# A change to a kernel

A Trainium2 kernel in raw Bass. Each change is traced through the code before it is run; then its result is given, and at the end why.

## The inputs

From the reference program:

~~~python
kernel_name = 'mk_conv_attn_hybrid_d2_conv_nchw256_58ef96'
~~~

The reference program's inputs, by name, type and shape:

~~~text
x: float32 [2, 256, 64, 64]
L0_conv_qw: float32 [64, 16, 3, 3]
L0_conv_kw: float32 [64, 16, 3, 3]
L0_conv_vw: float32 [64, 16, 3, 3]
L0_conv_c1w: float32 [64, 64, 1, 1]
L0_conv_c1b: float32 [64]
L0_conv_gnw: float32 [64]
L0_conv_gnb: float32 [64]
L1_attn_in_proj_w: float32 [2, 1024, 256]
L1_attn_conv_w: float32 [2, 512, 4]
L1_attn_conv_b: float32 [2, 512]
L1_attn_x_proj_w: float32 [2, 48, 512]
L1_attn_dt_proj_w: float32 [2, 512, 16]
L1_attn_dt_proj_b: float32 [2, 512]
L1_attn_A_log: float32 [2, 512, 16]
L1_attn_Dp: float32 [2, 512]
L1_attn_out_proj_w: float32 [2, 256, 512]
L1_attn_ln_g: float32 [256]
L1_attn_ln_b: float32 [256]
L1_attn_w1: float32 [512, 256]
L1_attn_b1: float32 [512]
L1_attn_w2: float32 [256, 512]
L1_attn_b2: float32 [256]
L1_ffn_gate_w: float32 [256, 8]
L1_ffn_gate_b: float32 [8]
L1_ffn_w1: float32 [8, 256, 1024]
L1_ffn_b1: float32 [8, 1024]
L1_ffn_w2: float32 [8, 1024, 256]
L1_ffn_b2: float32 [8, 256]
~~~

## The kernel

This version passes the check below. Parts that the changes do not touch are left out, as marked.

~~~python
import concourse.bass as bass
from concourse import mybir
from contextlib import ExitStack
F32 = mybir.dt.float32
BF16 = mybir.dt.bfloat16
U32 = mybir.dt.uint32
I32 = mybir.dt.int32
ALU = mybir.AluOpType
ACT = mybir.ActivationFunctionType
AX = mybir.AxisListType
ds = bass.ds
P = 128
B, C, IMG = 2, 256, 64
L = IMG * IMG
HEADS = 8
DH = 64
PAIRS = HEADS // 2
PAD = IMG + 2
CH = 512
NCH = L // CH
QT = L // P
EXPERTS = 8
CAP = 1280
GN_EPS = 1e-5
FLT_MAX = 3.4028234663852886e38
ONE = 1
def scratch(nc, name, shape, dt=F32):
    return nc.dram_tensor(name, shape, dt, kind="Internal").ap()
def stand(eng, sem):
    eng.sem_inc(sem, 1)
# ... lines 31 to 53 left out
def conv_phase(nc, ctx, ident, x, qw, kw, vw, c1w, c1b, gnw, gnb, q_full, k_full, v_split):
    def sb(name, shape, dt=F32):
        return ctx.enter_context(nc.sbuf_tensor(name, shape, dt))
# ... lines 57 to 62 left out
    ximg = sb("ximg", [P, L])
    xpads = [sb(f"xpad{j}", [P, PAD, PAD]) for j in range(2)]
    gated = sb("gated", [P, L])
    kimg = sb("kimg", [P, L])
    vparts = sb("v_parts", [P, 2, QT, 2 * DH], BF16)
# ... lines 68 to 77 left out
    ps_g = ctx.enter_context(nc.psum_tensor("ps_g", [P, 2], F32))
    ps_k = ctx.enter_context(nc.psum_tensor("ps_k", [P, 2, CH], F32))
    ps_q = ctx.enter_context(nc.psum_tensor("ps_q", [P, 2 * IMG], F32))
    ps_c = ctx.enter_context(nc.psum_tensor("ps_c", [P, 2 * IMG], F32))
    ps_v = ctx.enter_context(nc.psum_tensor("ps_v", [P, 2, CH], F32))
# ... lines 83 to 95 left out
    q_ready = sem("q_ready")
# ... lines 97 to 100 left out
    def pairs(eng, step):
        with eng.Fori(0, PAIRS // 2 - 1) as h:
# ... lines 103 to 107 left out
    with nc.Block() as block:
# ... lines 109 to 122 left out
        def _(sp):
# ... lines 124 to 132 left out
            for h in range(2):
                rows = slice(DH * h, DH * h + DH)
                sp.dma_start(wc1[rows, rows], c1w).then_inc(w_ready, 16)
                for j, v in enumerate((c1b, gnw, gnb)):
                    sp.dma_start(vecs[rows, j:j + 1], v.unsqueeze(1)).then_inc(w_ready, 16)
                n += 4
            assert n == N_CONV_W
            def step(i, b, last):
# ... lines 141 to 151 left out
                sp.wait_ge(q_ready, ONE + i + 1)
# ... lines 153 to 159 left out
        def _(pe):
# ... lines 161 to 164 left out
            def step(i, b, last_pair):
# ... lines 166 to 187 left out
                for c in range(NCH + 1):
# ... lines 189 to 204 left out
                    if c:
                        pe.wait_ge(vc_ready, ONE + i * NCH + c)
                        pe.wait_ge(v2_ready, ONE + i * NCH + c)
                        for k in range(4):
                            last = pe.transpose(ps_v[:, (c - 1) % 2, k * P:(k + 1) * P],
                                                vc[:, (c - 1) % 2, k * P:(k + 1) * P], ident[:, :])
# ... lines 211 to 215 left out
        def _(act):
            act.wait_ge(zeroed, ONE + ZEROED)
            def normalize(i, b, first=False):
                act.wait_ge(var_ready, ONE + i + 1)
                act.activation(col[:, 0:1], grp[:, 1:2], ACT.Sqrt, scale=-1.0, bias=eps[:, 0:1]).then_inc(std_ready, 1)
# ... lines 221 to 224 left out
                act.activation(inner[b], image(ximg), ACT.Identity, scale=col[:, 1:2], bias=col[:, 2:3]).then_inc(xn_ready, 1)
            def step(i, b, last_pair):
                act.wait_ge(k_stored, ONE + i * 16)
                for c in range(NCH):
                    cs = slice(c * CH, (c + 1) * CH)
                    act.wait_ge(k_summed, ONE + i * NCH + c + 1)
                    act.activation(kimg[:, cs], ps_k[:, c % 2, :], ACT.Copy).then_inc(k_ready, 1)
                act.wait_ge(q_summed, ONE + i + 1)
                act.activation(cat[:, :], ps_q[:, :], ACT.Copy, scale=1.0 / IMG).then_inc(cat_ready, 1)
                act.wait_ge(v_stored, ONE + i * 16)
                for c in range(NCH + 1):
                    if c < NCH:
                        act.wait_ge(v_summed, ONE + i * NCH + c + 1)
                        act.wait_ge(v_turned, ONE + i * NCH + c + 1)
                        act.activation(vc[:, c % 2, :], ps_k[:, c % 2, :], ACT.Copy).then_inc(vc_ready, 1)
                    if c:
                        g = c - 1
                        act.wait_ge(v_turned, ONE + i * NCH + c + 2)
                        act.activation(vparts[:, :, 4 * g:4 * g + 4, 0:DH],
                                       ps_v[:, g % 2, :].rearrange("p (t h c) -> p h t c", t=4, h=2),
                                       ACT.Copy).then_inc(v1_ready, 1)
# ... lines 246 to 253 left out
                act.activation(gated[:, :], gated[:, :], ACT.Identity, scale=col[:, 5:6], bias=col[:, 6:7]).then_inc(q_ready, 1)
# ... lines 255 to 258 left out
        def _(dve):
# ... lines 260 to 263 left out
            class Links:
                def __init__(s, turn):
                    s.turn, s.n = turn, 0
                def __call__(s, ins):
                    s.n += 1
                    ins.then_inc(dve_step, 1)
                    dve.wait_ge(dve_step, ONE + s.turn * STEPS + s.n)
# ... lines 271 to 277 left out
            def group_norm(link, i):
# ... lines 279 to 288 left out
                dve.tensor_tensor(grp[:, 1:2], col[:, 7:8], grp[:, 1:2], ALU.subtract).then_inc(var_ready, 1)
# ... lines 290 to 292 left out
            def sums(link, i, b, first=False):
# ... lines 294 to 298 left out
                for d, edge in ((0, IMG), (2, 1)):
                    dve.tensor_tensor(colsum[:, d, 1:IMG + 1], colsum[:, 1, 1:IMG + 1], xpads[b][:, edge, 1:IMG + 1], ALU.subtract)
                    dve.tensor_tensor(rowsum[:, d, 1:IMG + 1], rowsum[:, 1, 1:IMG + 1], xpads[b][:, 1:IMG + 1, edge],
                                      ALU.subtract).then_inc(sums_ready, 1)
            def step(i, b, last_pair):
# ... lines 304 to 307 left out
                for g in range(TILE_GROUPS):
                    dve.wait_ge(v1_ready, ONE + i * TILE_GROUPS + g + 1)
                    dve.tensor_tensor(vparts[:, :, 4 * g:4 * g + 4, DH:2 * DH],
                                      ps_v[:, g % 2, :].rearrange("p (t h c) -> p h t c", t=4, h=2),
                                      vparts[:, :, 4 * g:4 * g + 4, 0:DH], ALU.subtract).then_inc(v2_ready, 1)
# ... lines 313 to 324 left out
                        dve.bn_aggr(mv[:, :], stats[:, :, :].rearrange("p a b -> p (a b)")).then_inc(var2_ready, 1)
                dve.wait_ge(std2_ready, ONE + i + 1)
                link(dve.reciprocal(col[:, 4:5], col[:, 3:4]))
                link(dve.tensor_tensor(col[:, 5:6], col[:, 4:5], vecs[:, 1:2], ALU.mult))
                link(dve.tensor_tensor(col[:, 7:8], mv[:, 0:1], col[:, 5:6], ALU.mult))
                dve.tensor_tensor(col[:, 6:7], vecs[:, 2:3], col[:, 7:8], ALU.subtract).then_inc(qaff_ready, 1)
                link.end()
            link = Links(0)
            group_norm(link, 0)
            sums(link, 0, 0, True)
            dve.wait_ge(w_ready, ONE + 16 * N_CONV_W)
            link.end()
            pairs(dve, step)
def attention_phase(nc, ctx, ident, q_full, k_full, v_split, attn_out):
    def sb(name, shape, dt=F32):
        return ctx.enter_context(nc.sbuf_tensor(name, shape, dt))
    sem, start_semaphores = phase_semaphores(nc, ctx, "")
    qf = [sb(f"q_head{j}", [P, L]) for j in range(2)]
    kf = [sb(f"k_head{j}", [P, 4, CH]) for j in range(2)]
# ... lines 344 to 371 stand in the diff
            s.h, s.j, s.hp, s.t, s.u = h, j, hp, t, u
            s.g = h * QT + t
            s.before, s.after = not (first and opening), not (last and closing)
            s.j2 = 1 - j if isinstance(t, int) and t >= QT - 2 else j
            s.jb = 1 - j if first else j
            s.tb = QT - 1 if first else t - 1
            s.ja = 1 - j if last else j
            s.next_head = last
            s.hpa = hp + j
            s.q_next_head = isinstance(t, int) and t >= QT - 2
            s.q_after = not (closing and s.q_next_head)
            s.oh_again = isinstance(t, int) and t == 1 and not opening and not (isinstance(hp, int) and hp == 0)
    def tiles(eng, h, j, hp, step, opening, closing):
        step(Tile(h, j, hp, 0, 0, opening, closing, first=True))
        step(Tile(h, j, hp, 1, 1, opening, closing))
        with eng.Fori(1, QT // 2 - 1) as it:
            for u in range(2):
                step(Tile(h, j, hp, it * 2 + u, u, opening, closing))
        step(Tile(h, j, hp, QT - 2, 0, opening, closing))
        step(Tile(h, j, hp, QT - 1, 1, opening, closing, last=True))
    def heads(eng, step):
        tiles(eng, 0, 0, 0, step, True, False)
        tiles(eng, 1, 1, 0, step, False, False)
        with eng.Fori(1, HEADS // 2 - 1) as hp:
            for j in range(2):
# ... lines 397 to 409 stand in the diff
        def _(sp):
            def load(h, j):
                rows = ds(h * DH, DH)
                for half in range(2):
                    part = slice(DH * half, DH * half + DH)
                    sp.dma_start(kf[j][part], k_full[rows, :].rearrange("d (c two n) -> d two c n", two=2, n=CH)[:, half]).then_inc(loaded[j], 16)
                    sp.dma_start(qf[j][part], q_full[rows, :]).then_inc(loaded[j], 16)
                sp.dma_start(vv[j][:, :, :].rearrange("p t c -> p (t c)"), v_split[h]).then_inc(loaded[j], 16)
            def store(h, j):
                sp.wait_ge(o_ready, ONE + (h + 1) * QT + 2)
                sp.dma_start(attn_out[h], oh[:, j, :, :].rearrange("p t c -> p (t c)")).then_inc(o_stored, 16)
            load(0, 0)
            load(1, 1)
            with sp.Fori(1, HEADS // 2) as hp:
                for j in range(2):
                    store(hp * 2 + j - 2, j)
                    load(hp * 2 + j, j)
            store(HEADS - 2, 0)
            store(HEADS - 1, 1)
            sp.wait_ge(o_stored, ONE + 16 * HEADS)
# ... lines 430 to 482 stand in the diff
        def _(act):
            def exps(g, u, c):
                if c == 0:
                    act.wait_ge(max_ready, ONE + g + 1)
# ... lines 487 to 517 stand in the diff
                    stand(pool, stood)
# ... lines 519 to 532 stand in the diff
            heads(pool, step)
# ... lines 534 to 587 stand in the diff
    def sb(name, shape, dt=F32):
        return ctx.enter_context(nc.sbuf_tensor(name, shape, dt))
    sem, start_semaphores = phase_semaphores(nc, ctx, "")
    xin = sb("tk_x", [P, 2, 2, CH])
    oin = sb("tk_o", [P, 2, 4, 4 * DH])
    tt = sb("tk_t", [P, 2, 4, C])
    nt = sb("tk_n", [P, 2, 4, C])
    ut = sb("tk_u", [P, 2, 2, CH])
    stats, mv = sb("tk_stats", [P, 4, 6]), sb("tk_mv", [P, 4, 2])
    std, rstd, eps = sb("tk_std", [P, 4]), sb("tk_rstd", [P, 4]), sb("tk_eps", [P, 1])
    ps_x = ctx.enter_context(nc.psum_tensor("tk_ps_x", [P, 2, 2, CH], F32))
    ps_u = ctx.enter_context(nc.psum_tensor("tk_ps_u", [P, 2, 2, CH], F32))
    eps_ready = sem("tk_eps_ready")
    in_loaded = [sem(f"tk_in_loaded{j}") for j in range(2)]
    x_turned, t_ready, stats_step, var_ready, std_ready = (sem(f"tk_{n}") for n in ("x_turned", "t_ready", "stats_step", "var_ready", "std_ready"))
    n_ready, u_turned, u_ready, stood = (sem(f"tk_{n}") for n in ("n_ready", "u_turned", "u_ready", "stood"))
    stored = [sem(f"tk_stored{j}") for j in range(2)]
    N = B * NCH
    def chunks(eng, body):
        with eng.Fori(0, B) as b:
            with eng.Fori(0, NCH // 2) as h:
# ... lines 609 to 611 left out
    with nc.Block() as block:
        @block.sync
        def _(sp):
            def body(n, j, b, c):
                sp.wait_ge(t_ready, ONE + n * 2 + 2)
                stand(sp, stood)
                sp.dma_start(xin[:, j, :, :], x[ds(b * C, C), ds(c * CH, CH)].rearrange("(k p) l -> p k l", p=P)).then_inc(in_loaded[j], 16)
                sp.dma_start(oin[:, j, :, :], attn_out[ds(b * 4, 4), :, ds(c * 4 * DH, 4 * DH)].rearrange("g p n -> p g n")).then_inc(in_loaded[j], 16)
# ... lines 620 to 623 left out
        def _(pe):
            def turn_x(n, j, loads):
                pe.wait_ge(in_loaded[j], ONE + loads * 32)
                pe.wait_ge(t_ready, ONE + n * 2 + 2)
                for t in range(4):
                    for k in range(2):
                        last = pe.transpose(ps_x[:, j, t // 2, (t % 2) * C + k * P:(t % 2) * C + (k + 1) * P],
                                            xin[:, j, k, t * P:(t + 1) * P], ident[:, :])
                last.then_inc(x_turned, 1)
            def turn_u(n, j):
                pe.wait_ge(n_ready, ONE + n + 1)
                pe.wait_ge(u_ready, ONE + n)
                for t in range(4):
                    for k in range(2):
                        last = pe.transpose(ps_u[:, j, k, t * P:(t + 1) * P], nt[:, j, t, k * P:(k + 1) * P], ident[:, :])
# ... lines 639 to 648 left out
        def _(act):
            def body(n, j, b, c):
                act.wait_ge(var_ready, ONE + n + 1)
                act.activation(std[:, :], mv[:, :, 1], ACT.Sqrt, bias=eps[:, 0:1]).then_inc(std_ready, 1)
                act.wait_ge(t_ready, ONE + n * 2 + 6)
# ... lines 654 to 657 left out
                act.activation(ut[:, j, :, :], ps_u[:, j, :, :], ACT.Copy).then_inc(u_ready, 1)
# ... lines 659 to 664 left out
        def _(dve):
            def body(n, j, b, c):
                dve.wait_ge(x_turned, ONE + n + 1)
                dve.wait_ge(stored[j], ONE + b * (16 * NCH) + (c - j) * 16)
                for h in range(2):
                    o = oin[:, j, :, :].rearrange("p g (t c) -> p t g c", t=4)[:, 2 * h:2 * h + 2]
                    dve.tensor_tensor(tt[:, j, 2 * h:2 * h + 2, :].rearrange("p t (g c) -> p t g c", g=4),
                                      ps_x[:, j, h, :].rearrange("p (t g c) -> p t g c", t=2, g=4), o, ALU.add).then_inc(t_ready, 1)
                dve.wait_ge(t_ready, ONE + n * 2 + 6)
# ... lines 674 to 685 left out
                for t in range(4):
                    last = dve.tensor_scalar(nt[:, j, t, :], tt[:, j, t, :], mv[:, t, 0:1], rstd[:, t:t + 1],
                                             ALU.subtract, ALU.mult)
                last.then_inc(n_ready, 1)
            dve.memset(eps[:, :], GN_EPS).then_inc(eps_ready, 1)
            for t, v in ((t_ready, 4), (u_turned, 1), (u_ready, 1)):
                dve.sem_inc(t, v)
            chunks(dve, body)
def mamba_phase(nc, ctx, ident, w, u1, m_dirs):
    def sb(name, shape, dt=F32):
        return ctx.enter_context(nc.sbuf_tensor(name, shape, dt))
    sem, start_semaphores = phase_semaphores(nc, ctx, "mb_")
    N = B * NCH
    K = 4
    HK = K // 2
    S = 16
# ... lines 702 to 705 left out
    RING = 8
# ... lines 707 to 729 left out
    hh = sb("hh", [P, RING, HK, CH])
# ... lines 731 to 733 left out
    ps_p = ctx.enter_context(nc.psum_tensor("mb_ps_p", [P, 2, CH], F32))
    ps_c = ctx.enter_context(nc.psum_tensor("mb_ps_c", [P, CH], F32))
    ps_da = ctx.enter_context(nc.psum_tensor("mb_ps_da", [P, 3, CH], F32))
    ps_y = ctx.enter_context(nc.psum_tensor("mb_ps_y", [P, HK, CH], F32))
# ... lines 738 to 791 left out
    def after():
# ... lines 793 to 797 left out
    def run(eng, begin, step, end):
# ... lines 799 to 801 left out
        with eng.Fori(1, N - 1) as n:
# ... lines 803 to 805 left out
        last = Step(N - 1, 1, front=False, later=False)
        last.use0 -= USES - len(order(True, True, False))
        last.parity = last.use0 % 2
        step(last)
        end(after())
# ... lines 811 to 818 left out
    def half(h):
        return slice(HK * h, HK * h + HK)
    start_semaphores()
    with nc.Block() as block:
# ... lines 823 to 895 left out
        def _(pe):
# ... lines 897 to 928 left out
            def spread_c(s, q):
# ... lines 930 to 932 left out
                if r in C_ON_DVE:
                    pe.wait_ge(hc_dve, ONE + k * len(C_ON_DVE) + C_ON_DVE.index(r))
                    row = S + r % S
                    pe.matmul(ps_c[:, :], pick[:, row:row + 1].broadcast_to([P, P]), xbc[:, j, :], start=True, stop=True).then_inc(c_spread, 1)
            def accumulate(s, q):
                k, r = (s.k, q) if q >= 0 else (s.k - 1, q + SLOTS)
                if r in C_ON_DVE:
                    pe.wait_ge(hc_dve, ONE + k * len(C_ON_DVE) + C_ON_DVE.index(r) + 1)
                else:
                    pe.wait_ge(hc_pool, ONE + k * len(C_ON_POOL) + C_ON_POOL.index(r) + 1 + 2)
                if r % S == 0:
                    pe.wait_ge(y_ready, ONE + k * 2 + r // S)
                for kk in range(HK):
                    last = pe.matmul(ps_y[:, kk, :], ident[:, :], hh[:, r % RING, kk, :], start=(r % S == 0), stop=(r % S == S - 1))
# ... lines 947 to 952 left out
            def step(s):
                for q in range(SLOTS):
# ... lines 955 to 959 left out
                    if s.front:
                        for e in range(K):
                            if q in PE_CONV[e]:
                                conv(s, e, PE_CONV[e].index(q), 2)
# ... lines 964 to 966 left out
                    for h in range(2):
                        if s.tail and q in PE_OUT[h]:
                            out_proj(s, h, PE_OUT[h].index(q), 2)
                    if s.front:
                        if q in PE_XP:
                            x_proj(s, PE_XP.index(q), 2)
# ... lines 973 to 1004 left out
        def _(act):
            def data(j):
                return slice(3, W) if j == 0 else slice(0, CH)
# ... lines 1008 to 1010 left out
            def x_copy(s, name, j):
                ps = take(s, *name)
                act.activation(xpre[:, name[1], data(j)], ps, ACT.Copy).then_inc(p_free, 1)
            def halos(s, name, j, k, n):
                act.wait_ge(p_free, taken(s, *name))
                stand(act, stood)
                edge, spot = (slice(CH, W), slice(0, 3)) if j == 0 else (slice(0, 3), slice(CH, W))
                act.activation(xpre[:, :, spot], halo[:, j], ACT.Identity, scale=kept(n)).then_inc(halo_done, 1)
                act.wait_ge(halo_done, ONE + k + 1)
                act.activation(halo[:, j], xpre[:, :, edge], ACT.Copy)
# ... lines 1021 to 1025 left out
            def z_copy(s, e):
# ... lines 1027 to 1029 left out
                act.activation(zs[:, e, :], ps, ACT.Copy).then_inc(p_free, 1)
# ... lines 1031 to 1038 left out
            def xp_copy(s):
# ... lines 1040 to 1044 left out
                act.activation(xf[:, :], ps, ACT.Copy).then_inc(xp_taken, 1)
                act.activation(xbc[:, s.nj, :], ps, ACT.Copy).then_inc(p_free, 1)
            def xp_part2(s):
                act.wait_ge(x_res, ONE + s.k + 2)
                act.activation(xbc[2 * BC:P, s.nj, :], xf[2 * BC:P, :], ACT.Copy).then_inc(x_part2, 1)
# ... lines 1050 to 1056 left out
            def soft(s, h):
                act.wait_ge(p_free, taken(s, "dt", HK * h + HK - 1))
                act.activation(dtx[:, s.nj, half(h)], dtx[:, s.nj, half(h)], ACT.Exp, scale=-1.0).then_inc(soft_exp, 1)
                act.wait_ge(soft_exp, ONE + (s.k + 1) * 2 + h + 1)
                act.activation(dtx[:, s.nj, half(h)], dtx[:, s.nj, half(h)], ACT.Ln, bias=one[:, 0:1]).then_inc(soft_done, 1)
            def decays(s, q):
# ... lines 1063 to 1065 left out
                for kk in range(HK):
# ... lines 1067 to 1069 left out
                    act.activation(ps_da[:, exp_bank(e), :], dt[:, j, blk, :], ACT.Exp,
                                   scale=amat[:, j, blk, r % S:r % S + 1]).then_inc(da_ready, 1)
            def save(s, q):
# ... lines 1073 to 1077 left out
                act.activation(state[:, j, i:i + 2, half(r // S)], hh[:, r % RING:r % RING + 2, :, end],
                               ACT.Identity, scale=kept(n)).then_inc(saved, 1)
            def out_copy(s, h):
# ... lines 1081 to 1083 left out
                act.activation(mo[:, 2 * h:2 * h + 2, :].rearrange("p t c -> p (t c)"), ps, ACT.Copy).then_inc(p_free, 1)
# ... lines 1085 to 1147 left out
        def _(pool):
# ... lines 1149 to 1162 left out
            def input_part(s, q):
# ... lines 1164 to 1169 left out
                pool.tensor_tensor(hh[:, r % RING], dtx[:, j, half(r // S)],
                                   bb[:, r % S, :].unsqueeze(1).broadcast_to([P, HK, CH]), ALU.mult).then_inc(bx_done, 1)
            def output_part(s, q):
                pool.wait_ge(saved, ONE + s.k * S + q // 2 + 1 + S)
                pool.wait_ge(c_loaded[C_ON_POOL.index(q) % 2], ONE + (s.k * (len(C_ON_POOL) // 2) + C_ON_POOL.index(q) // 2 + 1) * 16)
                pool.tensor_tensor(hh[:, q % RING], hh[:, q % RING],
                                   cc[:, C_ON_POOL.index(q) % 2, :].unsqueeze(1).broadcast_to([P, HK, CH]), ALU.mult).then_inc(hc_pool, 1)
            def residual(s):
# ... lines 1178 to 1180 left out
                pool.tensor_tensor(xf[2 * BC:P, :], xf[2 * BC:P, :], xbc[2 * BC:P, s.nj, :], ALU.subtract).then_inc(x_res, 1)
                pool.wait_ge(x_res, ONE + s.k + 2)
            def split(s):
# ... lines 1184 to 1186 left out
                pool.tensor_tensor(xbc[3 * BC:P, s.nj, :], xf[3 * BC:P, :], xbc[3 * BC:P, s.nj, :], ALU.subtract).then_inc(x_split, 1)
                pool.wait_ge(x_split, ONE + s.k + 2)
            def add_dt(s, j, k, h):
                pool.wait_ge(soft_done, ONE + k * 2 + h + 1)
                pool.tensor_tensor(dt[:, j, half(h)], dt[:, j, half(h)], dtx[:, j, half(h)], ALU.add).then_inc(dt_ready, 1)
            def weigh(s, j, k, h):
                pool.wait_ge(dt_ready, ONE + k * 2 + h + 1)
                pool.tensor_tensor(dtx[:, j, half(h)], dt[:, j, half(h)], xs[:, j, half(h)], ALU.mult).then_inc(dtx_ready, 1)
            def gate(s, j, k, h):
                pool.wait_ge(y_ready, ONE + k * 2 + h + 1)
                pool.wait_ge(silu_z, ONE + k + 1)
                src = zs[:, half(h)] if j == 0 else zs[:, half(h), ::-1]
                pool.tensor_tensor(gt[:, half(h)], gt[:, half(h)], src, ALU.mult).then_inc(gated, 1)
# ... lines 1200 to 1233 left out
        def _(dve):
            def scans(s, q):
# ... lines 1236 to 1238 left out
                for kk in range(HK):
# ... lines 1240 to 1242 left out
                    h, a = hh[:, q % RING, kk, :], ps_da[:, exp_bank(e), :]
# ... lines 1244 to 1246 left out
            def outputs(s, q):
                k, r = (s.k, q) if q >= 0 else (s.k - 1, q + SLOTS)
                if r in C_ON_DVE:
                    dve.wait_ge(saved, ONE + k * S + r // 2 + 1 + S)
                    dve.wait_ge(c_spread, ONE + k * len(C_ON_DVE) + C_ON_DVE.index(r) + 1)
                    dve.tensor_tensor(hh[:, r % RING], hh[:, r % RING], ps_c[:, :].unsqueeze(1).broadcast_to([P, HK, CH]),
                                      ALU.mult).then_inc(hc_dve, 1)
            def skip(s, j, k, h):
                dve.wait_ge(summed, ONE + k * SLOTS + (h + 1) * S + RING)
# ... lines 1256 to 1272 left out
            def begin(s):
                dve.wait_ge(w_loaded, ONE + 16 * N_MAMBA_W)
                for j in range(2):
                    for k in range(K):
                        for t in range(4):
                            last = dve.tensor_scalar(cwd[:, j, k, t, :], ident[:, :], cw[:, j, k, t:t + 1], None, ALU.mult)
# ... lines 1279 to 1285 left out
            for t, v in ((p_free, 2), (scanned, 4), (summed, RING), (saved, S), (hc_pool, 2)):
# ... lines 1287 to 1289 left out
def mlp_phase(nc, ctx, ident, w, t1, m_dirs, t2, xn, lg, xbuf):
    def sb(name, shape, dt=F32):
        return ctx.enter_context(nc.sbuf_tensor("ml_" + name, shape, dt))
    sem, start_semaphores = phase_semaphores(nc, ctx, "ml_")
    N = B * NCH
    FB = 4
# ... lines 1296 to 1305 left out
    hid, pt = sb("hid", [P, 2, CH]), sb("pt", [P, FB, CH])
    ps_t = ctx.enter_context(nc.psum_tensor("ml_ps_t", [P, 2, CH], F32))
# ... lines 1308 to 1317 left out
    h_normed, x_normed, turned, turned_copied = (sem(n) for n in ("h_normed", "x_normed", "turned", "turned_copied"))
# ... lines 1319 to 1343 left out
    with nc.Block() as block:
        @block.sync
        def _(sp):
# ... lines 1347 to 1364 left out
            def step(i, j, h):
                q = 1 - j
                if has(i, "a"):
# ... lines 1368 to 1370 left out
                    sp.dma_start(rows[i + 1], zero[:, :]).then_inc(zeroed, 16)
# ... lines 1372 to 1384 left out
            rows = xbuf[0:EXPERTS * CAP, :].rearrange("(n p t) c -> n p (t c)", n=N, p=P)
# ... lines 1386 to 1411 left out
        def _(pe):
            def turn(i, what, src, count):
                pe.wait_ge(count, ONE + (i + 2 if what == "a" else i))
                pe.wait_ge(turned_copied, ONE + use(i, what))
                for t in range(4):
                    for k in range(2):
                        last = pe.transpose(ps_t[:, k, t * P:(t + 1) * P], src(t, k), ident[:, :])
                last.then_inc(turned, 1)
# ... lines 1420 to 1456 left out
        def _(act):
            def step(i, j, h):
# ... lines 1459 to 1471 left out
                if has(i, "a"):
                    act.wait_ge(turned, ONE + use(i, "a") + 1)
# ... lines 1474 to 1478 left out
                if has(i, "c"):
                    act.wait_ge(turned, ONE + use(i, "c") + 1)
                    act.wait_ge(l_ready, ONE + i - 1)
                    act.activation(xt[:, :, :], ps_t[:, :, :], ACT.Copy).then_inc(turned_copied, 1)
# ... lines 1483 to 1486 left out
        def _(dve):
# ... lines 1488 to 1492 left out
            def step(i, j, h):
# ... lines 1494 to 1509 left out
                if has(i, "b"):
                    for f in range(FB):
# ... lines 1512 to 1514 left out
                        dve.scalar_tensor_tensor(pt[:, f, :], hid[:, f % 2, :], 0.01, hid[:, f % 2, :], ALU.mult, ALU.max).then_inc(act_ready, 1)
# ... lines 1516 to 1545 left out
def routing_phase(nc, ctx, lg, tri, slot, scat, weight):
    def sb(name, shape, dt=F32):
        return ctx.enter_context(nc.sbuf_tensor("rt_" + name, shape, dt))
# ... lines 1549 to 1562 left out
    with nc.Block() as block:
# ... lines 1564 to 1583 left out
        def _(dve):
# ... lines 1585 to 1591 left out
            dve.tensor_tensor(sh[:, :, :], lg[:, :, :], wide(mx), ALU.subtract).then_inc(sh_ready, 1)
# ... lines 1593 to 1617 left out
def experts_phase(nc, ctx, ident, w, xn, scat, xbuf, ybuf):
    def sb(name, shape, dt=F32):
        return ctx.enter_context(nc.sbuf_tensor("ex_" + name, shape, dt))
    sem, start_semaphores = phase_semaphores(nc, ctx, "ex_")
    E, F = EXPERTS, 1024
    FB, RC = F // P, 256
# ... lines 1624 to 1636 left out
    turned, x_copied, h_ready, relued, y_ready, y_added, stood = (
        sem(n) for n in ("turned", "x_copied", "h_ready", "relued", "y_ready", "y_added", "stood"))
    y_stored = [sem(f"y_stored{j}") for j in range(2)]
    rows = sb("rows", [P, 4, 4, C])
    rows_loaded = [sem(f"rows_loaded{j}") for j in range(4)]
    scattered = [sem(f"scattered{j}", 0) for j in range(4)]
    N = B * NCH
# ... lines 1644 to 1649 left out
    with nc.Block() as block:
        @block.sync
        def _(sp):
            def load_rows(n):
                sp.dma_start(rows[:, n % 4].rearrange("p t c -> p (t c)"), xn[n]).then_inc(rows_loaded[n % 4], 16)
# ... lines 1655 to 1672 left out
            def chunk(n, m, r, last=False):
                if not (last and m >= TURN - 2):
                    sp.wait_ge(turned, ONE + n + 1)
# ... lines 1676 to 1702 left out
        def _(pe):
            def turn(n, q, loads):
                pe.wait_ge(x_loaded[q], ONE + loads)
                pe.wait_ge(x_copied, ONE + n)
                for t in range(2):
                    for k in range(2):
                        last = pe.transpose(ps_x[:, q, k * RC + t * P:k * RC + (t + 1) * P], xr[:, q, t, k * P:(k + 1) * P], ident[:, :])
                last.then_inc(turned, 1)
# ... lines 1711 to 1745 left out
        def _(dve):
            def copy(n, q):
                dve.wait_ge(turned, ONE + n + 1)
# ... lines 1749 to 1771 left out
def gather_phase(nc, ctx, ident, ybuf, slot, weight, t2, out):
    def sb(name, shape, dt=F32):
        return ctx.enter_context(nc.sbuf_tensor("ga_" + name, shape, dt))
    sem, _ = phase_semaphores(nc, ctx, "ga_")
    N = B * NCH
# ... lines 1777 to 1784 left out
    ps_o = ctx.enter_context(nc.psum_tensor("ga_ps_o", [P, 2, 2, CH], F32))
    t_loaded = [sem(f"t_loaded{j}") for j in range(D)]
    y_loaded = [sem(f"y_loaded{j}") for j in range(D)]
    zeroed, weighed, masked, chosen, kept_step, added, turned, copied = (
        sem(n) for n in ("zeroed", "weighed", "masked", "chosen", "kept_step", "added", "turned", "copied"))
    stored = [sem(f"stored{j}") for j in range(2)]
    flat = lambda t: t.rearrange("p t c -> p (t c)")
    with nc.Block() as block:
# ... lines 1793 to 1811 left out
        def _(sp):
            for n in range(N):
                j = n % D
                if n >= D:
                    sp.wait_ge(turned, n - D + 1)
                sp.dma_start(flat(tin[:, j]), t2[n]).then_inc(t_loaded[j], 16)
        @block.vector
        def _(dve):
            dve.memset(zero[:, :], 0.0).then_inc(zeroed, 1)
            for n in range(N):
# ... lines 1822 to 1827 left out
                dve.tensor_scalar(flat(bound[:, q]), flat(y), FLT_MAX, -FLT_MAX, ALU.min, ALU.max).then_inc(bounded, 1)
# ... lines 1829 to 1838 left out
        def _(pe):
            for n in range(N):
# ... lines 1841 to 1847 left out
                last.then_inc(turned, 1)
        @block.scalar
        def _(act):
            def prepare(n):
# ... lines 1852 to 1858 left out
                act.activation(flat(safe[:, q]), zero[:, :], ACT.Copy).then_inc(cleared, 1)
            act.wait_ge(zeroed, 1)
            prepare(0)
            for n in range(N):
# ... lines 1863 to 1865 left out
                act.wait_ge(turned, n + 1)
                if n >= 2:
                    act.wait_ge(stored[q], 16 * (n // 2))
                act.activation(ot[:, q], ps_o[:, q], ACT.Copy).then_inc(copied, 1)
# ... lines 1870 to 1877 left out
def hybrid_kernel(nc, a, out):
# ... lines 1879 to 1883 left out
    with ExitStack() as whole:
        ident = whole.enter_context(nc.sbuf_tensor("ident", [P, P], F32))
        ident_ready = whole.enter_context(nc.semaphore("ident_ready"))
        with nc.Block() as block:
            @block.gpsimd
            def _(pool):
                pool.memset(ident[:, :], 0.0).then_inc(ident_ready, 1)
# ... lines 1891 to 1950 left out
~~~

## The check

Each version is built for the chip and then run in the instruction-level simulator with its race detector on. The run must end, and the outputs must be finite and agree with the reference within bounds. A version can fail by a data race, a semaphore race, a deadlock, NaN or inf, wrong values, a read of memory that it has not written, or a refusal by the build. The simulator fills memory that was never written with NaN and refuses most reads of bytes that still belong to an earlier tile.

## Change 1, to the kernel above

~~~diff
--- before.py
+++ after.py
@@ -344,28 +344,26 @@
     vv = [sb(f"v12_{j}", [P, QT, P], BF16) for j in range(2)]
     qcur = [sb(f"q_tile{j}", [P, P]) for j in range(2)]
     prob = [sb(f"prob{j}", [P, L]) for j in range(2)]
-    RING = 4
-    pt = sb("p_turned", [P, RING, CH])
-    lo = sb("p_lo", [P, RING, CH], BF16)
+    UNITS, KEYS = 4, 2 * CH
+    BLOCKS = KEYS // P
+    pt = sb("p_turned", [P, UNITS, KEYS])
+    lo = sb("p_lo", [P, UNITS, KEYS], BF16)
     mx, nmx = sb("mx", [P, 2, 4]), sb("nmx", [P, 2])
     rs, rsum, rinv = sb("rs", [P, 2, 4]), sb("rsum", [P, 2]), sb("rinv", [P, 2])
     otmp = sb("otmp", [P, DH])
     oh = sb("o_head", [P, 2, QT, DH])
-    ps_s = ctx.enter_context(nc.psum_tensor("ps_s", [P, 2, 2, CH], F32))
-    ps_t = ctx.enter_context(nc.psum_tensor("ps_t", [P, 2, CH], F32))
+    ps_s = ctx.enter_context(nc.psum_tensor("ps_s", [P, 2, CH], F32))
+    ps_t = ctx.enter_context(nc.psum_tensor("ps_t", [P, 2, 2, CH], F32))
     ps_o = ctx.enter_context(nc.psum_tensor("ps_o", [P, 2, CH], F32))
     loaded = [sem(f"head_loaded{j}") for j in range(2)]
     q_ready, s_ready, s_copied, max_ready, exp_ready = sem("q_ready"), sem("s_ready"), sem("s_copied"), sem("max_ready"), sem("exp_ready")
     t_ready, pt_act, pt_dve, lo_ready, pv_done = sem("t_ready"), sem("pt_act"), sem("pt_dve"), sem("lo_ready"), sem("pv_done")
     o_ready, o_stored, fin_step, stood = sem("o_ready"), sem("o_stored"), sem("fin_step"), sem("at_stood")
     LOADS = 5
-    PAIR = 4
-    TG = L // CH
-    LAG = 3
+    LAG = 2
     scale = 1.0 / 16.0
-    ON_ACT, ON_DVE = (2, 3, 5, 6, 7), (0, 1, 4)
-    HALF = PAIR // 2
-    SECOND_AT, FIRST_AT, Q_AT = 1, 5, 1
+    ACT_TURNS, DVE_TURNS = UNITS + 1, UNITS - 1
+    rows = [slice(DH * h, DH * h + DH) for h in range(2)]
     hi_view = pt[:, :, :].bitcast(BF16)
     class Tile:
         def __init__(s, h, j, hp, t, u, opening, closing, first=False, last=False):
@@ -397,13 +395,17 @@
                 tiles(eng, hp * 2 + j, j, hp, step, False, False)
         tiles(eng, HEADS - 2, 0, HEADS // 2 - 1, step, False, False)
         tiles(eng, HEADS - 1, 1, HEADS // 2 - 1, step, False, True)
-    def turned(eng, g, k):
-        if k < 0:
-            g, k = g - 1, k + TG
-        if k in ON_ACT:
-            eng.wait_ge(pt_act, ONE + g * len(ON_ACT) + ON_ACT.index(k) + 1)
+    def turned(eng, g, k, h):
+        if h == 0:
+            eng.wait_ge(pt_act, ONE + (g + 1) * ACT_TURNS + k + 1)
+        elif k < DVE_TURNS:
+            eng.wait_ge(pt_dve, ONE + (g + 1) * DVE_TURNS + k + 1)
         else:
-            eng.wait_ge(pt_dve, ONE + g * len(ON_DVE) + ON_DVE.index(k) + 1)
+            eng.wait_ge(pt_act, ONE + (g + 1) * ACT_TURNS + UNITS + 1)
+    def by_half(t, k, h):
+        return t[:, k, :].rearrange("p (m q) -> p m q", q=P)[:, :, rows[h]]
+    def half_bank(k, h):
+        return ps_t[:, k % 2, h, :].rearrange("p (m q) -> p m q", q=DH)
     start_semaphores()
     with nc.Block() as block:
         @block.sync
@@ -430,53 +432,59 @@
         @block.tensor
         def _(pe):
             def scores(g, u, j, p):
-                pe.wait_ge(s_copied, ONE + g * PAIR + p + 1)
+                pe.wait_ge(s_copied, ONE + g * UNITS + p)
                 for half in range(2):
-                    rows = slice(DH * half, DH * half + DH)
-                    last = pe.matmul(ps_s[:, p % 2, half, :], qcur[u][rows, :], kf[j][rows, p, :], start=True, stop=True)
+                    last = pe.matmul(ps_s[:, half, :], qcur[u][rows[half], :], kf[j][rows[half], p, :], start=True, stop=True)
                 last.then_inc(s_ready, 1)
+            def turnable(s, k):
+                pe.wait_ge(exp_ready, ONE + s.g * UNITS + k + 1)
+                for h in range(2):
+                    if k < 2:
+                        turned(pe, s.g - 1, k + 2, h)
+                    else:
+                        turned(pe, s.g, k - 2, h)
             def transposes(s, k):
-                pe.wait_ge(exp_ready, ONE + s.g * PAIR + k // 2 + 1)
-                turned(pe, s.g, k - 2)
-                for m in range(4):
-                    last = pe.transpose(ps_t[:, k % 2, m * P:(m + 1) * P],
-                                        prob[s.u][:, (4 * k + m) * P:(4 * k + m + 1) * P], ident[:, :])
+                for m in range(BLOCKS):
+                    for h in range(2):
+                        last = pe.transpose(ps_t[:, k % 2, h, m * DH:(m + 1) * DH],
+                                            prob[s.u][rows[h], (BLOCKS * k + m) * P:(BLOCKS * k + m + 1) * P], ident[rows[h], rows[h]])
                 last.then_inc(t_ready, 1)
             def values(g, u, j, k):
-                pe.wait_ge(lo_ready, ONE + g * TG + k + 1)
+                pe.wait_ge(lo_ready, ONE + (g * UNITS + k) * 2 + 2)
                 if k == 0:
                     pe.wait_ge(o_ready, ONE + g + 1)
-                for m in range(4):
-                    his = hi_view[:, k % RING, 2 * m * P + 1:2 * (m + 1) * P:2]
-                    los = lo[:, k % RING, m * P:(m + 1) * P]
-                    pe.matmul(ps_o[:, u, 0:P], his, vv[j][:, 4 * k + m, :], start=(k == 0 and m == 0), stop=False)
-                    last = pe.matmul(ps_o[:, u, 0:DH], los, vv[j][:, 4 * k + m, 0:DH], start=False, stop=(k == TG - 1 and m == 3))
+                for m in range(BLOCKS):
+                    his = hi_view[:, k, 2 * m * P + 1:2 * (m + 1) * P:2]
+                    los = lo[:, k, m * P:(m + 1) * P]
+                    pe.matmul(ps_o[:, u, 0:P], his, vv[j][:, BLOCKS * k + m, :], start=(k == 0 and m == 0), stop=False)
+                    last = pe.matmul(ps_o[:, u, 0:DH], los, vv[j][:, BLOCKS * k + m, 0:DH], start=False,
+                                     stop=(k == UNITS - 1 and m == BLOCKS - 1))
                 last.then_inc(pv_done, 1)
             def step(s):
-                for k in range(TG):
-                    transposes(s, k)
+                for k in range(UNITS):
+                    turnable(s, k)
                     if k >= LAG:
                         values(s.g, s.u, s.j, k - LAG)
                     elif s.before:
-                        values(s.g - 1, 1 - s.u, s.jb, TG - LAG + k)
-                    if s.after and k == SECOND_AT:
-                        for p in range(HALF, PAIR):
-                            scores(s.g + 1, 1 - s.u, s.ja, p)
-                    if s.q_after and k == FIRST_AT:
-                        pe.wait_ge(q_ready, ONE + s.g + 3)
-                        if s.q_next_head:
-                            pe.wait_ge(loaded[s.j2], ONE + (s.hpa + 1) * 16 * LOADS)
-                        for p in range(HALF):
-                            scores(s.g + 2, s.u, s.j2, p)
+                        values(s.g - 1, 1 - s.u, s.jb, UNITS - LAG + k)
+                    transposes(s, k)
+                    if k == 0 and s.after:
+                        scores(s.g + 1, 1 - s.u, s.ja, UNITS - 1)
+                    if k >= 1 and s.q_after:
+                        if k == 1:
+                            pe.wait_ge(q_ready, ONE + s.g + 3)
+                            if s.q_next_head:
+                                pe.wait_ge(loaded[s.j2], ONE + (s.hpa + 1) * 16 * LOADS)
+                        scores(s.g + 2, s.u, s.j2, k - 1)
                 if not s.after:
                     for k in range(LAG):
-                        values(s.g, s.u, s.j, TG - LAG + k)
+                        values(s.g, s.u, s.j, UNITS - LAG + k)
             pe.wait_ge(loaded[0], ONE + 16 * LOADS)
             pe.wait_ge(q_ready, ONE + 1)
-            for p in range(PAIR):
+            for p in range(UNITS):
                 scores(0, 0, 0, p)
             pe.wait_ge(q_ready, ONE + 2)
-            for p in range(HALF):
+            for p in range(UNITS - 1):
                 scores(1, 1, 0, p)
             heads(pe, step)
         @block.scalar
@@ -487,31 +495,30 @@
                 cs = slice(c * 2 * CH, (c + 1) * 2 * CH)
                 act.activation(prob[u][:, cs], prob[u][:, cs], ACT.Exp, bias=nmx[:, u:u + 1],
                                accum_out=rs[:, u, c:c + 1]).then_inc(exp_ready, 1)
-            def turn(s, k):
-                act.wait_ge(t_ready, ONE + s.g * TG + k + 1)
-                act.wait_ge(pv_done, ONE + s.g * TG + k + 1)
-                act.activation(pt[:, k % RING, :], ps_t[:, k % 2, :], ACT.Copy).then_inc(pt_act, 1)
+            def turn(s, k, h):
+                act.wait_ge(t_ready, ONE + s.g * UNITS + k + 1)
+                act.wait_ge(pv_done, ONE + s.g * UNITS + k + 1)
+                act.activation(by_half(pt, k, h), half_bank(k, h), ACT.Copy).then_inc(pt_act, 1)
             def step(s):
+                turn(s, 0, 0)
+                exps(s.g, s.u, 2)
+                turn(s, 1, 0)
                 exps(s.g, s.u, 3)
-                turn(s, 2)
-                turn(s, 3)
+                turn(s, 2, 0)
                 if s.after:
                     exps(s.g + 1, 1 - s.u, 0)
-                turn(s, 5)
+                turn(s, 3, 0)
+                turn(s, 3, 1)
                 if s.after:
                     exps(s.g + 1, 1 - s.u, 1)
-                turn(s, 6)
-                turn(s, 7)
-                if s.after:
-                    exps(s.g + 1, 1 - s.u, 2)
             act.preload_act_table(ACT.Exp)
-            for c in range(3):
+            for c in range(2):
                 exps(0, 0, c)
             heads(act, step)
         @block.gpsimd
         def _(pool):
             def tile_of(s):
-                pool.wait_ge(s_ready, ONE + (s.g + 1) * PAIR)
+                pool.wait_ge(s_ready, ONE + (s.g + 1) * UNITS)
                 stand(pool, stood)
                 if s.q_next_head:
                     pool.wait_ge(loaded[1 - s.j], ONE + (s.hpa + 1) * 16 * LOADS)
@@ -519,14 +526,16 @@
                     pool.tensor_copy(qcur[s.u][:, :], qf[1 - s.j][:, s.u * P:(s.u + 1) * P]).then_inc(q_ready, 1)
                 else:
                     pool.tensor_copy(qcur[s.u][:, :], qf[s.j][:, ds((s.t + 2) * P, P)]).then_inc(q_ready, 1)
-            def lows(s, k):
-                turned(pool, s.g, k)
-                pool.tensor_tensor(lo[:, k % RING, :], pt[:, k % RING, :], hi_view[:, k % RING, 1::2], ALU.subtract).then_inc(lo_ready, 1)
+            def lows(s, k, h):
+                turned(pool, s.g, k, h)
+                his = hi_view[:, k, 1::2].rearrange("p (m q) -> p m q", q=P)[:, :, rows[h]]
+                pool.tensor_tensor(by_half(lo, k, h), by_half(pt, k, h), his, ALU.subtract).then_inc(lo_ready, 1)
             def step(s):
-                for k in range(TG):
-                    lows(s, k)
-                    if k == Q_AT and s.q_after:
-                        tile_of(s)
+                if s.q_after:
+                    tile_of(s)
+                for k in range(UNITS):
+                    for h in range(2):
+                        lows(s, k, h)
             pool.wait_ge(loaded[0], ONE + 16 * LOADS)
             for u in range(2):
                 pool.tensor_copy(qcur[u][:, :], qf[0][:, u * P:(u + 1) * P]).then_inc(q_ready, 1)
@@ -534,54 +543,55 @@
         @block.vector
         def _(dve):
             def copies(g, u, p):
-                dve.wait_ge(s_ready, ONE + g * PAIR + p + 1)
-                dve.tensor_scalar(prob[u][:, 2 * p * CH:2 * (p + 1) * CH], ps_s[:, p % 2, :, :].rearrange("p a n -> p (a n)"), scale, -FLT_MAX,
+                dve.wait_ge(s_ready, ONE + g * UNITS + p + 1)
+                dve.tensor_scalar(prob[u][:, p * KEYS:(p + 1) * KEYS], ps_s[:, :, :].rearrange("p a n -> p (a n)"), scale, -FLT_MAX,
                                   ALU.mult, ALU.max, accum_out=mx[:, u, p:p + 1]).then_inc(s_copied, 1)
             def maximum(g, u):
-                dve.wait_ge(s_copied, ONE + g * PAIR + PAIR + 2)
+                dve.wait_ge(s_copied, ONE + g * UNITS + UNITS)
                 dve.tensor_reduce(nmx[:, u:u + 1], mx[:, u, :], AX.X, ALU.max, negate=True).then_inc(max_ready, 1)
             def turn(s, k):
-                dve.wait_ge(t_ready, ONE + s.g * TG + k + 1)
-                dve.wait_ge(pv_done, ONE + s.g * TG + k + 1)
-                dve.tensor_copy(pt[:, k % RING, :], ps_t[:, k % 2, :]).then_inc(pt_dve, 1)
+                dve.wait_ge(t_ready, ONE + s.g * UNITS + k + 1)
+                dve.wait_ge(pv_done, ONE + s.g * UNITS + k + 1)
+                dve.tensor_copy(by_half(pt, k, 1), half_bank(k, 1)).then_inc(pt_dve, 1)
             def total(g, u):
-                dve.wait_ge(exp_ready, ONE + (g + 1) * PAIR)
+                dve.wait_ge(exp_ready, ONE + (g + 1) * UNITS)
                 dve.tensor_reduce(rsum[:, u:u + 1], rs[:, u, :], AX.X, ALU.add).then_inc(fin_step, 1)
                 dve.wait_ge(fin_step, ONE + g * 3 + 1)
                 dve.reciprocal(rinv[:, u:u + 1], rsum[:, u:u + 1]).then_inc(fin_step, 1)
             def finish(g, t, u, j):
                 dve.wait_ge(fin_step, ONE + g * 3 + 2)
-                dve.wait_ge(pv_done, ONE + (g + 1) * TG + 4)
+                dve.wait_ge(pv_done, ONE + (g + 2) * UNITS)
                 dve.tensor_scalar(otmp[:, :], ps_o[:, u, DH:P], rinv[:, u:u + 1], None, ALU.mult).then_inc(fin_step, 1)
                 dve.wait_ge(fin_step, ONE + g * 3 + 3)
                 dst = oh[:, j, t, :] if isinstance(t, int) else oh[:, j, ds(t, 1), :].rearrange("p a c -> p (a c)")
                 dve.scalar_tensor_tensor(dst, ps_o[:, u, 0:DH], rinv[:, u:u + 1], otmp[:, :], ALU.mult, ALU.add).then_inc(o_ready, 1)
             def step(s):
                 turn(s, 0)
-                turn(s, 1)
                 if s.before:
                     total(s.g - 1, 1 - s.u)
                 if s.after:
-                    for p in range(HALF, PAIR):
-                        copies(s.g + 1, 1 - s.u, p)
+                    copies(s.g + 1, 1 - s.u, UNITS - 1)
                     maximum(s.g + 1, 1 - s.u)
-                turn(s, 4)
+                turn(s, 1)
+                if s.q_after:
+                    copies(s.g + 2, s.u, 0)
                 if s.before:
                     if s.oh_again:
                         dve.wait_ge(o_stored, ONE + (s.h - 1) * 16)
                     finish(s.g - 1, s.tb, 1 - s.u, s.jb)
+                turn(s, 2)
                 if s.q_after:
-                    for p in range(HALF):
-                        copies(s.g + 2, s.u, p)
+                    copies(s.g + 2, s.u, 1)
+                    copies(s.g + 2, s.u, 2)
                 if not s.after:
                     total(s.g, s.u)
                     finish(s.g, s.t, s.u, s.j)
-            for t, v in ((s_copied, 2), (pv_done, 4), (o_ready, 2)):
+            for t, v in ((pt_act, ACT_TURNS), (pt_dve, DVE_TURNS), (pv_done, UNITS), (o_ready, 2)):
                 dve.sem_inc(t, v)
-            for p in range(PAIR):
+            for p in range(UNITS):
                 copies(0, 0, p)
             maximum(0, 0)
-            for p in range(HALF):
+            for p in range(UNITS - 1):
                 copies(1, 1, p)
             heads(dve, step)
 def tokens_phase(nc, ctx, ident, x, attn_out, t1, u1):
~~~

### Trace

1. The diff, hunk by hunk.
 - Constants and buffers: `pt` and `lo` become `[P, 4, 1024]`. `ps_s` shrinks to 2 banks, `ps_t` grows to `[P, 2, 2, CH]` (4 banks), and `ps_o` keeps 2. `LAG` is 2, and `rows` becomes a phase-level list.
 - `turned` takes a half; `by_half` and `half_bank` are new.
 - PE: `scores` is single-buffered, `turnable` is split out, `transposes` works on 64-row halves, and `values` works on 8 blocks.
 - ACT: turns (0,0), (1,0), (2,0), (3,0), (3,1), and a new order of `exps`.
 - Pool: `lows` by half; `tile_of` moves to the front of the step.
 - DVE: turns 0, 1, 2 of half 1, a new order of `copies`, `finish` waits `(g + 2) * UNITS`; initial increments now cover `pt_act`, `pt_dve`, `pv_done` and `o_ready`.

2. Space. PSUM is 2 + 4 + 2 = 8 banks, as before (4 + 2 + 2). In SBUF, `pt` goes from 8 to 16 KiB and `lo` from 4 to 8. The main tiles are `qf` 32, `kf` 16, `vv` 16, `qcur` 1, `prob` 32, `pt` 16, `lo` 8, `oh` 16: about 137 KiB, far below the roughly 208 KiB in the Trainium skill's SBUF page. Space closes.

3. Names. `rows` inside SP's `load` is a local assignment, so it only shadows there. `scores`, `by_half`, `lows` and `transposes` read the list. The removed names `PAIR`, `TG`, `RING`, `HALF`, `ON_ACT` have no use left in the printed attention code.

4. Transposes. `prob[s.u][rows[h], ...]` is [64, 128], `ident[rows[h], rows[h]]` is [64, 64] with the same start partition, and the output is [128, 64]. For h=1, `ident[64:128, 64:128]` is a true identity. Columns m*64..m*64+63 for m=0..7 fill exactly 512 floats. Do two row tiles write one bank? The TensorE tiling warning in the skill's PSUM page forbids that at the same time. The address `ps_t[:, k % 2, h, ...]` gives each half its own 2 KiB bank, and `ps_s[:, half, :]` does the same for scores. The hazard does not arise.

5. Layout. `half_bank` is (m, 64 queries) and `by_half` is columns m*128 + 64h + q. So block m of `pt[:, k]` has 128 queries in order, and `his` for m=7 covers odd bf16 elements 1793..2047 of 2048. `vv[j][:, BLOCKS * k + m]` reaches 8*3+7 = 31. In `lows`, `1::2` has 1024 elements split as 8 by 128, with the same half selected in `lo`, `pt` and `his`. All Pool operands are in SBUF. Values agree.

6. Does single-buffered `ps_s` count correctly? `scores` waits `ONE + g * UNITS + p`, which means all earlier units are copied. PE order is (0,0..3), (1,0..2), then per tile (g+1,3), (g+2,0), (g+2,1), (g+2,2). DVE copies in that order. The old offset 2 on `s_copied` is gone from the initial increments and from `maximum`, which now waits `g*4+4`. For g=0 that is exactly the four copies. Closed.

7. `turned` with its offsets. `pt_act` starts at ONE+5. For g=0, k=0, `turnable` asks `turned(-1, 2, h)`: `pt_act` ONE+3 and `pt_dve` ONE+3, both met by the initial increments. For g=1, k=0: ONE+8, which is init 5 plus three turns, so turn (2,0) of tile 0. For k=1, h=1: `pt_act` ONE+5+5, turn (3,1) of tile 0. For k=2 of tile g: index 1 of that tile. Bank k%2 is therefore emptied in both halves before its next write.

8. Can DVE's initial increment of `pt_act` race with ACT's? ACT's first turn waits `pv_done >= ONE + 1`. PE cannot raise `pv_done` before `lo_ready`, which needs a turn. So only DVE's `pv_done` increment meets it, and DVE issues that after the `pt_act` one in the tuple order. The two sources of `pt_act` are ordered; PE's own first `pv_done` follows too.

9. `pt` and `lo` reuse. `turn(g, k)` waits `pv_done` g*4+k+1; less the 4 initial counts, this is `values(g-1, k)`. For k=2 that is issued in step g at k=0, before transposes(g,0); for k=3 at k=1. `values` waits `lo_ready` (g*4+k)*2+2, both halves, so Pool's reads of the old `pt` are finished too. `lows` overwrites `lo` only after a turn that waited for those values. Pool's two consecutive halves read nothing written by each other, so the warning about unordered Q7 cores is not met.

10. `prob` reuse. `copies(g+2, u, 0)` follows `turn(s, 1)`, whose `t_ready` wait covers transposes 0 and 1. Copies 1 and 2 follow `turn(s, 2)`, covering 0..2. `copies(g+1, ..., 3)` follows `turn(s, 0)` of tile g, so every transpose of g-1 is done. `nmx` and `rs` of tile g-1 are protected by `total(g-1)` waiting `exp_ready` g*4 before `maximum(g+1)`, and `exps(g+1, ..., 0)` waits for that maximum.

11. Does the order of waits close a cycle? Middle tile g. PE k=0 needs exps(g,0), done by ACT in step g-1, and turns of unit 2 of g-1. It then issues values(g-1,2), transposes 0 and scores(g+1,3). DVE can turn 0, total, copy and take the maximum. PE k=1 needs unit 3's turns and `lows(g-1,3)`, then `q_ready` g+3 from `tile_of(g)`, whose `s_ready` need (g+1)*4 came in step g-1; scores(g+2,0) needs copy (g+1,3), already possible. PE k=2 needs exps(g,2), which ACT reaches after turn (0,0), and `lows(g,0)`; `o_ready` ONE+g+1 means finish(g-2), done in step g-1. DVE's `finish(g-1)` needs values(g-1,3), issued at PE k=1. Transposes(g,2) let DVE turn 2 and copy (g+2,1); PE k=3 issues its transposes before waiting on that copy. ACT's exps(g+1,0) needs only the maximum above. No cycle.

12. First and last tiles. Tile 0 skips `before`; ACT has done exps 0 and 1 and does 2 and 3 in the step. Tile 255 skips `after`; PE runs values 2 and 3 at the end, and `finish` waits 257*4, equal to 4 + 256*4. `o_ready` totals init 2 plus 256, matching SP's `(h + 1) * QT + 2` at h=7.

13. `ps_o`: `values(g,0)` starts bank u after finish(g-2), and `finish(g-1)` reads the other bank. `qcur[u]` is rewritten after `s_ready` (g+1)*4, when all scores of g have been computed. Head loads still wait for the finished previous head, and `values` uses `jb` only for units 2 and 3 of the prior head.

14. Weighing. No fault was met. The riskiest new access is the half-row transpose into `ps_t` banks drained by two engines, closed by `turned(pe, s.g, k - 2, h)` for both halves with the offset counts of step 7. Residual doubt lies in the builder's view of the 64-row fp32 transpose and of several waits in a row. The forecast is a pass.

Verdict before the run: it passes the check (chance of passing: 85 in 100).

### Result

The version passed the check. It also gave the right result on a Trainium2 chip.

## Why change 1 passed

A near version failed with a data race:

~~~text
RaceCondition: Single-core race (core 0)
WRITE(rs) without proper synchronization with prior op READ(rs) which is DVE instruction #201, but this WRITE is only synchronized with DVE instructions through #199.
Prior Instruction I-11707 : DVE TensorReduce wait:S[exp_ready]>=5 out=[dt.float32@rsum_set:[[2, 128], [1, 1]]] in=[dt.float32@rs_set:[[8, 128], [1, 4]]] op=AluOpType.add axis=AxisListType.X  update:S[fin_step]++1
[cut]
~~~

From that version to this one:

~~~diff
--- before.py
+++ after.py
@@ -568,10 +568,10 @@
             def step(s):
                 turn(s, 0)
+                if s.before:
+                    total(s.g - 1, 1 - s.u)
                 if s.after:
                     copies(s.g + 1, 1 - s.u, UNITS - 1)
                     maximum(s.g + 1, 1 - s.u)
                 turn(s, 1)
-                if s.before:
-                    total(s.g - 1, 1 - s.u)
                 if s.q_after:
                     copies(s.g + 2, s.u, 0)
~~~

The place where the near version broke is the reuse of `rs`. Tiles g-1 and g+1 share `rs[:, 1 - u]`. In step g, `total(s.g - 1, 1 - s.u)` reads it, and ACT's `exps(s.g + 1, 1 - s.u, 0)` overwrites it through `accum_out`, after waiting for `max_ready`. So `max_ready` of tile g+1 must not rise until the read is finished.

The version puts `total` ahead of `maximum(s.g + 1, 1 - s.u)`. Inside `total`, `dve.wait_ge(fin_step, ONE + g * 3 + 1)` holds DVE until the reduce has completed, so the later `max_ready` carries that completion to ACT.

The near version ran `total` after `turn(s, 1)`, behind `maximum`. Its message names the read: a TensorReduce from `rs` into `rsum` waiting `exp_ready` >= 5, which is `ONE + (g + 1) * UNITS` for g = 0, so `total(0, 0)` in step 1. The writer is not named. It is likely `exps(2, 0, 0)`, ordered only through DVE #199, likely `maximum(2, 0)`, while the read is #201. The rule comes from the message and the code: a wait covers only what its increment follows.

The trace in hindsight. The forecast was right. Step 10 decided it: it puts `total(g-1)` before `maximum(g+1)` and ties `exps(g+1, ..., 0)` to that maximum, which is the order the near version lacked.

Step 13 is false in one phrase: "`values` uses `jb` only for units 2 and 3 of the prior head". The code has `s.jb = 1 - j if first else j`, so on every other tile `jb` is the current head.

The other recounted numbers hold. Step 14's doubts about the 64-row transpose and the consecutive waits are settled by the build, the simulator run and the chip result. It ranked the `ps_t` banks riskiest, while the near version broke at `rs`.

To carry over. When a software pipeline is reordered, check for each shared slot that its last reader has completed before the increment that releases the next writer, here `total` before `maximum`.
